# Start-up weight staging reordered by hidden chunk, start-up and final transposes spread over idle PSUM banks, and a finer-grained last group

A Trainium2 kernel in raw Bass, reviewed for correctness before it was run.

## The reference

~~~python
import numpy as np
import jax
import jax.numpy as jnp
def _softmax(x, axis=-1):
    return jax.nn.softmax(x, axis=axis)
def _gelu(x):
    return jax.nn.gelu(x, approximate=True)
def _silu(x):
    return jax.nn.silu(x)
def _sigmoid(x):
    return jax.nn.sigmoid(x)
def _layernorm(x, axis=-1, eps=1e-05):
    m = jnp.mean(x, axis=axis, keepdims=True)
    v = jnp.var(x, axis=axis, keepdims=True)
    return (x - m) / jnp.sqrt(v + eps)
def _scatter_add(tgt, idx, src, axis=0):
    return tgt.at[idx].add(src)
def _segment_sum(src, seg, n):
    return jax.ops.segment_sum(src, seg, n)
kernel_name = 'mk_cond_resid_d1_seqx_r2_372cbf'
def setup_inputs(seed: int=0):
    np.random.seed(seed)
    _w = jnp.asarray
    def _rec_inputs():
        import jax
        import jax.numpy as jnp
        _rk = jax.random.key(seed)
        x = -0.0003929 + 0.9999 * jax.random.normal(jax.random.fold_in(_rk, 1), (128, 128, 512), jnp.float32)
        _lenS = 128 - jax.random.randint(jax.random.fold_in(_rk, 7), (128,), 0, max(1, 128 // 4) + 1, jnp.int32)
        _lenS2 = 128 - jax.random.randint(jax.random.fold_in(_rk, 8), (128,), 0, max(1, 128 // 4) + 1, jnp.int32)
        cond_1024 = 0.00782532 + 1.00527 * jax.random.normal(jax.random.fold_in(_rk, 11), (128, 512), jnp.float32)
        return (x, cond_1024)
    x, cond_1024 = _rec_inputs()
    def _L0_cond_setup():
        import jax, jax.numpy as jnp
        import numpy as np
        EPS = 1e-08
        key = jax.random.key(seed)
        ks = jax.random.split(key, 8)
        B, S, D, H = (8, 1024, 512, 512)
        scale = 1.0 / np.sqrt(D)
        return {'input_seq': jax.random.normal(ks[0], (B, S, D), dtype=jnp.float32), 'initial_hidden': jax.random.normal(ks[1], (B, H), dtype=jnp.float32), 'W_f': jax.random.normal(ks[2], (H, D), dtype=jnp.float32) * scale, 'b_f': jnp.zeros((H,), dtype=jnp.float32), 'W_i': jax.random.normal(ks[3], (H, D), dtype=jnp.float32) * scale, 'b_i': jnp.zeros((H,), dtype=jnp.float32), 'W_h': jax.random.normal(ks[4], (H, D), dtype=jnp.float32) * scale, 'b_h': jnp.zeros((H,), dtype=jnp.float32)}
    _L0_cond_all = _L0_cond_setup()
    _L0_cond_in = {k: v for k, v in _L0_cond_all.items() if k in ('W_f', 'b_f', 'W_i', 'b_i', 'W_h', 'b_h')}
    del _L0_cond_all
    return {'x': x, 'cond_1024': cond_1024, 'L0_cond_W_f': _L0_cond_in['W_f'], 'L0_cond_b_f': _L0_cond_in['b_f'], 'L0_cond_W_i': _L0_cond_in['W_i'], 'L0_cond_b_i': _L0_cond_in['b_i'], 'L0_cond_W_h': _L0_cond_in['W_h'], 'L0_cond_b_h': _L0_cond_in['b_h']}
def reference(x, cond_1024, L0_cond_W_f, L0_cond_b_f, L0_cond_W_i, L0_cond_b_i, L0_cond_W_h, L0_cond_b_h):
    import jax
    import jax.numpy as jnp
    def _L0_cond_ref(input_seq, initial_hidden, W_f, b_f, W_i, b_i, W_h, b_h):
        import jax, jax.numpy as jnp
        import numpy as np
        EPS = 1e-08
        forget_gate = jax.nn.sigmoid(jnp.einsum('bsd,hd->bsh', input_seq, W_f) + b_f)
        input_gate = jax.nn.sigmoid(jnp.einsum('bsd,hd->bsh', input_seq, W_i) + b_i)
        gate_sum = forget_gate + input_gate + EPS
        forget_norm = forget_gate / gate_sum
        input_norm = input_gate / gate_sum
        candidate = jnp.einsum('bsd,hd->bsh', input_seq, W_h) + b_h
        new_info = input_norm * candidate
        log_ret = jnp.log(forget_norm + EPS)
        log_cumprod = jnp.cumsum(log_ret, axis=1)
        B, _, H = log_cumprod.shape
        padded = jnp.concatenate([jnp.zeros((B, 1, H), dtype=log_cumprod.dtype), log_cumprod], axis=1)
        scaling = jnp.exp(log_cumprod[:, -1:, :] - padded[:, :-1, :])
        hidden = jnp.cumsum(scaling * new_info, axis=1)
        hidden = hidden + jnp.exp(log_cumprod) * initial_hidden[:, None, :]
        return hidden
    x = x + _L0_cond_ref(x, cond_1024, L0_cond_W_f, L0_cond_b_f, L0_cond_W_i, L0_cond_b_i, L0_cond_W_h, L0_cond_b_h)
    return x
_drawn_inputs = setup_inputs
def setup_inputs(seed=0):
    import zlib
    import numpy as np
    out = dict(_drawn_inputs(seed))
    spreads = {'L0_cond_b_f': (0.0, 2.0), 'L0_cond_b_i': (0.0, 2.0), 'L0_cond_b_h': (0.0, 2.0)}
    factors = {'L0_cond_W_f': 3.734, 'L0_cond_W_i': 3.713}
    for name, (base, spread) in spreads.items():
        noise = np.random.default_rng([zlib.crc32(name.encode()), seed]).standard_normal(out[name].shape)
        drawn = base * np.exp(spread * noise) if base else spread * noise
        out[name] = jnp.asarray(drawn.astype(out[name].dtype))
    for name, factor in factors.items():
        out[name] = (out[name] * factor).astype(out[name].dtype)
    return out
~~~

## The kernel before

This version passed the check below.

~~~python
from contextlib import ExitStack
import concourse.bass as bass
from concourse import mybir
P = 128
F32 = mybir.dt.float32
F32R = mybir.dt.float32r
ALU = mybir.AluOpType
ACT = mybir.ActivationFunctionType
BATCH, TIME, DIM = 128, 128, 512
HIDDEN = 512
GB = 4
GROUPS = BATCH // GB
TOK = GB * TIME
KC = DIM // P
HC = HIDDEN // P
PAD = TIME + 1
SLOTS = 4
EPS = 1e-8
FORGET, INPUT, CAND = range(3)
assert TIME == P and TOK == 512 and GROUPS % SLOTS == 0 and KC == HC == GB == 4
def build(nc, x, cond, w_f, b_f, w_i, b_i, w_h, b_h, out):
    ctx = ExitStack()
    with ctx:
        def sb(name, shape, dt=F32):
            return ctx.enter_context(nc.sbuf_tensor(name, shape, dt))
        def bank(name):
            return ctx.enter_context(nc.psum_tensor(name, [P, TOK], F32))
        def sem(name):
            return ctx.enter_context(nc.semaphore(name))
        x_tile = [sb(f"x_tile{s}", [P, GB, DIM]) for s in range(SLOTS)]
        xt_high = [sb(f"xt_high{s}", [P, KC, TOK], F32R) for s in range(2)]
        xt_low = [sb(f"xt_low{s}", [P, KC, TOK], F32R) for s in range(2)]
        wt_high = sb("wt_high", [P, 3, KC, HIDDEN], F32R)
        wt_low = sb("wt_low", [P, 3, KC, HIDDEN], F32R)
        forget = sb("forget", [P, HC, TOK])
        inp = sb("inp", [P, HC, TOK])
        norm = sb("norm", [P, HC, TOK])
        info = sb("info", [P, HC, TOK])
        log_ret = sb("log_ret", [P, HC, GB * PAD])
        cum_log = sb("cum_log", [P, HC, GB * PAD])
        decay = sb("decay", [P, HC, TOK])
        scaled = sb("scaled", [P, HC, TOK])
        keep_pad = sb("keep_pad", [P, GB * PAD])
        keep = sb("keep", [P, TOK])
        ident = sb("ident", [P, P])
        eps = sb("eps", [P, 1])
        cond_rows = sb("cond_rows", [BATCH, HIDDEN])
        cond_t = sb("cond_t", [P, HC, BATCH])
        cond_group = sb("cond_group", [P, HC, GB])
        bias_rows = sb("bias_rows", [3 * HC, P])
        bias = sb("bias", [P, 3 * HC])
        last_decay = x_tile[GROUPS % SLOTS]
        w_rows = [forget, inp, norm]
        logit_bank = [[bank(f"logits{s}_{k}") for k in range(3)] for s in range(2)]
        xt_bank = bank("xt_bank")
        ht_bank = bank("ht_bank")
        w_banks = [*logit_bank[1], ht_bank]
        x_loaded = [sem(f"x_loaded{s}") for s in range(SLOTS)]
        stored = [sem(f"stored{s}") for s in range(SLOTS)]
        last_stored = [sem(f"last_stored{b}") for b in range(GB)]
        w_loaded = [sem(f"w_loaded{k}") for k in range(3)]
        small_loaded = [sem("bias_loaded"), sem("cond_loaded")]
        consts_zeroed = sem("consts_zeroed")
        ident_ready = sem("ident_ready")
        consts_ready = sem("consts_ready")
        small_transposed = sem("small_transposed")
        small_ready = sem("small_ready")
        w_transposed = sem("w_transposed")
        w_high_ready = sem("w_high_ready")
        w_low_ready = sem("w_low_ready")
        xt_ready = sem("xt_ready")
        x_high_ready = sem("x_high_ready")
        x_low_ready = sem("x_low_ready")
        logits_ready = [sem(f"logits_ready{k}") for k in range(3)]
        forget_ready = sem("forget_ready")
        input_ready = sem("input_ready")
        gate_sum_ready = sem("gate_sum_ready")
        cand_gated = sem("cand_gated")
        log_sum_ready = sem("log_sum_ready")
        recip_ready = sem("recip_ready")
        forget_normed = sem("forget_normed")
        info_ready = sem("info_ready")
        log_ret_ready = sem("log_ret_ready")
        cum_log_ready = sem("cum_log_ready")
        scaling_ready = sem("scaling_ready")
        cond_group_ready = sem("cond_group_ready")
        info_scaled = sem("info_scaled")
        info_summed = sem("info_summed")
        hidden_ready = sem("hidden_ready")
        ht_ready = sem("ht_ready")
        out_ready = sem("out_ready")
        def quarters(it, k, more=0):
            return it * (4 * SLOTS) + (4 * k + more)
        def decay_of(last_group):
            return last_decay if last_group else decay
        def seg(t, h):
            return t[:, h, :].rearrange("p (b s) -> p b s", s=PAD)
        block = ctx.enter_context(nc.Block())
        @block.sync
        def _(sp):
            def load(it, k):
                s = k % SLOTS
                first = it * (SLOTS * GB) + k * GB
                sp.dma_start(
                    x_tile[s][:, :, :], x[bass.ds(first, GB), :, :].rearrange("b s d -> s b d")
                ).then_inc(x_loaded[s], 16)
            def store(it, k):
                s = k % SLOTS
                first = it * (SLOTS * GB) + k * GB
                sp.wait_ge(out_ready, quarters(it, k, 4))
                sp.dma_start(
                    out[bass.ds(first, GB), :, :].rearrange("b s d -> s b d"), x_tile[s][:, :, :]
                ).then_inc(stored[s], 16)
            def store_last(it, k):
                for b in range(GB):
                    sp.wait_ge(out_ready, quarters(it, k, b + 1))
                    sp.dma_start(
                        out[GB * (it * SLOTS + k) + b, :, :], x_tile[k % SLOTS][:, b, :]
                    ).then_inc(last_stored[b], 16)
            def period(it, k, more):
                store(it, k - 1)
                if more:
                    sp.wait_ge(stored[(k - 1) % SLOTS], it * 16 + 16 * ((k - 1) // SLOTS + 1))
                    load(it, k + SLOTS - 1)
            def load_weights(kind, w):
                sp.dma_start(
                    w_rows[kind][:, :, :], w.rearrange("(c p) d -> p c d", p=P)
                ).then_inc(w_loaded[kind], 16)
            load_weights(FORGET, w_f)
            load(0, 0)
            load_weights(INPUT, w_i)
            for k, b in enumerate((b_f, b_i, b_h)):
                sp.dma_start(
                    bias_rows[k * HC : (k + 1) * HC, :], b.rearrange("(c p) -> c p", p=P)
                ).then_inc(small_loaded[0], 16)
            load_weights(CAND, w_h)
            sp.dma_start(cond_rows[:, :], cond).then_inc(small_loaded[1], 16)
            for k in range(1, SLOTS):
                load(0, k)
            with sp.Fori(0, GROUPS // SLOTS - 1) as it:
                for k in range(1, SLOTS + 1):
                    period(it, k, True)
            for k in range(1, SLOTS):
                period(GROUPS // SLOTS - 1, k, False)
            store_last(GROUPS // SLOTS - 1, SLOTS - 1)
            for s in range(SLOTS):
                sp.wait_ge(stored[s], 16 * (GROUPS // SLOTS - (s == SLOTS - 1)))
            for b in range(GB):
                sp.wait_ge(last_stored[b], 16)
        @block.gpsimd
        def _(pool):
            nc.gpsimd.memset(ident[:, :], 0.0).then_inc(consts_zeroed, 1)
            pool.wait_ge(consts_zeroed, 1)
            nc.gpsimd.affine_select(
                out=ident[:, :], in_=ident[:, :], compare_op=ALU.not_equal, fill=1.0,
                base=0, pattern=[[-1, P]], channel_multiplier=1,
            ).then_inc(ident_ready, 1)
            def sum_gates(it, k, h, first=False):
                pool.wait_ge(input_ready, quarters(it, k, h + 1))
                if not first:
                    pool.wait_ge(info_ready, quarters(it, k, h - 3))
                nc.gpsimd.tensor_tensor(
                    norm[:, h, :], forget[:, h, :], inp[:, h, :], ALU.add
                ).then_inc(gate_sum_ready, 1)
            def take_cond(it, k, first=False):
                if first:
                    pool.wait_ge(small_ready, 2)
                else:
                    pool.wait_ge(hidden_ready, quarters(it, k))
                nc.gpsimd.tensor_copy(
                    cond_group[:, :, :], cond_t[:, :, bass.ds(it * (SLOTS * GB) + k * GB, GB)]
                ).then_inc(cond_group_ready, 1)
            def period(it, k, first=False):
                sum_gates(it, k, 0, first)
                sum_gates(it, k, 1, first)
                take_cond(it, k, first)
                sum_gates(it, k, 2, first)
                sum_gates(it, k, 3, first)
            period(0, 0, first=True)
            with pool.Fori(0, GROUPS // SLOTS - 1) as it:
                for k in range(1, SLOTS + 1):
                    period(it, k)
            for k in range(1, SLOTS):
                period(GROUPS // SLOTS - 1, k)
        @block.scalar
        def _(act):
            def split_high(it, k, c):
                act.wait_ge(xt_ready, quarters(it, k, c + 1))
                nc.scalar.copy(xt_high[k % 2][:, c, :], xt_bank[:, :]).then_inc(x_high_ready, 1)
            def recurrence(it, k, split, chunks=range(HC), last_group=False):
                decay = decay_of(last_group)
                nc.scalar.preload_act_table_set("natural_log_exp_and_others")
                for h in chunks:
                    act.wait_ge(gate_sum_ready, quarters(it, k, h + 1))
                    nc.scalar.activation(
                        norm[:, h, :], norm[:, h, :], ACT.Ln, bias=eps[:, 0:1]
                    ).then_inc(log_sum_ready, 1)
                for h in chunks:
                    act.wait_ge(log_sum_ready, quarters(it, k, h + 1))
                    nc.scalar.activation(
                        norm[:, h, :], norm[:, h, :], ACT.Exp, scale=-1.0
                    ).then_inc(recip_ready, 1)
                if split:
                    split_high(it, k + 2, 0)
                for h in chunks:
                    act.wait_ge(forget_normed, quarters(it, k, h + 1))
                    nc.scalar.activation(
                        seg(log_ret, h)[:, :, 1:PAD],
                        forget[:, h, :].rearrange("p (b s) -> p b s", s=TIME),
                        ACT.Ln, bias=eps[:, 0:1],
                    ).then_inc(log_ret_ready, 1)
                if last_group:
                    act.wait_ge(hidden_ready, quarters(it, k))
                    act.wait_ge(stored[GROUPS % SLOTS], 16 * (GROUPS // SLOTS))
                else:
                    act.wait_ge(ht_ready, quarters(it, k))
                for h in chunks:
                    act.wait_ge(cum_log_ready, quarters(it, k, h + 1))
                    cum = seg(cum_log, h)
                    nc.scalar.activation(
                        decay[:, h, :].rearrange("p (b s) -> p b s", s=TIME), cum[:, :, 1:PAD], ACT.Exp
                    )
                    for b in range(GB):
                        last = nc.scalar.activation(
                            scaled[:, h, b * TIME : (b + 1) * TIME], cum[:, b, 0:TIME],
                            ACT.Exp, bias=cum[:, b, TIME:PAD], scale=-1.0,
                        )
                    last.then_inc(scaling_ready, 1)
                if split:
                    split_high(it, k + 2, 1)
            def gates(it, k, split, chunks=range(HC)):
                nc.scalar.preload_act_table_set("sigmoid_and_others")
                for h in chunks:
                    for kind, gate, ready in ((FORGET, forget, forget_ready), (INPUT, inp, input_ready)):
                        act.wait_ge(logits_ready[kind], quarters(it, k, h + 1))
                        nc.scalar.activation(
                            gate[:, h, :], logit_bank[h % 2][kind][:, :], ACT.Sigmoid,
                            bias=bias[:, kind * HC + h : kind * HC + h + 1],
                        ).then_inc(ready, 1)
                    if split and h in (1, 2):
                        split_high(it, k + 1, h + 1)
            def weights_high(kind):
                for n in range(kind * KC, (kind + 1) * KC):
                    act.wait_ge(w_transposed, n + 1)
                    nc.scalar.copy(
                        wt_high[:, kind, n % KC, :], w_banks[n % len(w_banks)][:, :]
                    ).then_inc(w_high_ready, 1)
            weights_high(FORGET)
            for c in range(KC):
                split_high(0, 0, c)
            weights_high(INPUT)
            act.wait_ge(small_transposed, 1)
            nc.scalar.copy(bias[:, :], logit_bank[0][INPUT][:, 0 : 3 * HC]).then_inc(small_ready, 1)
            weights_high(CAND)
            act.wait_ge(small_transposed, 2)
            nc.scalar.copy(cond_t[:, :, :], logit_bank[0][CAND][:, :]).then_inc(small_ready, 1)
            for c in range(2):
                split_high(0, 1, c)
            act.wait_ge(small_ready, 1)
            act.wait_ge(consts_ready, 4)
            act.wait_ge(w_transposed, 3 * KC)
            gates(0, 0, True)
            with act.Fori(0, GROUPS // SLOTS - 1) as it:
                for k in range(1, SLOTS + 1):
                    recurrence(it, k - 1, True)
                    gates(it, k, True)
            last_it = GROUPS // SLOTS - 1
            for k in range(1, SLOTS - 1):
                recurrence(last_it, k - 1, True)
                gates(last_it, k, True)
            recurrence(last_it, SLOTS - 2, False)
            for chunks in ((0, 1), (2, 3)):
                gates(last_it, SLOTS - 1, False, chunks)
                recurrence(last_it, SLOTS - 1, False, chunks, last_group=True)
        @block.vector
        def _(dve):
            def split_low(it, k, c):
                dve.wait_ge(x_high_ready, quarters(it, k, c + 1))
                nc.vector.tensor_tensor(
                    xt_low[k % 2][:, c, :], xt_bank[:, :], xt_high[k % 2][:, c, :].bitcast(F32),
                    ALU.subtract,
                ).then_inc(x_low_ready, 1)
            def gate_candidate(it, k, h):
                dve.wait_ge(input_ready, quarters(it, k, h + 1))
                dve.wait_ge(logits_ready[CAND], quarters(it, k, h + 1))
                nc.vector.scalar_tensor_tensor(
                    info[:, h, :], logit_bank[h % 2][CAND][:, :],
                    bias[:, CAND * HC + h : CAND * HC + h + 1], inp[:, h, :], ALU.add, ALU.mult,
                ).then_inc(cand_gated, 1)
            def norm_forget(it, k, h):
                dve.wait_ge(recip_ready, quarters(it, k, h + 1))
                nc.vector.tensor_tensor(
                    forget[:, h, :], forget[:, h, :], norm[:, h, :], ALU.mult
                ).then_inc(forget_normed, 1)
            def norm_info(it, k, h):
                dve.wait_ge(cand_gated, quarters(it, k, h + 1))
                nc.vector.tensor_tensor(
                    info[:, h, :], info[:, h, :], norm[:, h, :], ALU.mult
                ).then_inc(info_ready, 1)
            def sum_logs(it, k, h):
                dve.wait_ge(log_ret_ready, quarters(it, k, h + 1))
                nc.vector.tensor_tensor_scan(
                    cum_log[:, h, :], keep_pad[:, :], log_ret[:, h, :], 0.0, ALU.mult, ALU.add
                ).then_inc(cum_log_ready, 1)
            def scale_info(it, k, h):
                dve.wait_ge(scaling_ready, quarters(it, k, h + 1))
                dve.wait_ge(info_ready, quarters(it, k, h + 1))
                nc.vector.tensor_tensor(
                    info[:, h, :], info[:, h, :], scaled[:, h, :], ALU.mult
                ).then_inc(info_scaled, 1)
            def sum_info(it, k, h):
                dve.wait_ge(info_scaled, quarters(it, k, h + 1))
                nc.vector.tensor_tensor_scan(
                    scaled[:, h, :], keep[:, :], info[:, h, :], 0.0, ALU.mult, ALU.add
                ).then_inc(info_summed, 1)
            def add_initial(it, k, h, last_group=False):
                decay = decay_of(last_group)
                dve.wait_ge(info_summed, quarters(it, k, h + 1))
                for b in range(GB):
                    t = slice(b * TIME, (b + 1) * TIME)
                    last = nc.vector.scalar_tensor_tensor(
                        decay[:, h, t], decay[:, h, t], cond_group[:, h, b : b + 1],
                        scaled[:, h, t], ALU.mult, ALU.add,
                    )
                last.then_inc(hidden_ready, 1)
            def add_x(it, k, b):
                dve.wait_ge(ht_ready, quarters(it, k, b + 1))
                nc.vector.tensor_tensor(
                    x_tile[k % SLOTS][:, b, :], ht_bank[:, :], x_tile[k % SLOTS][:, b, :], ALU.add
                ).then_inc(out_ready, 1)
            def period(it, k, split=True, last=False):
                for h in range(HC):
                    norm_forget(it, k - 1, h)
                if split:
                    split_low(it, k + 1, 0)
                for h in range(HC):
                    norm_info(it, k - 1, h)
                    sum_logs(it, k - 1, h)
                dve.wait_ge(cond_group_ready, it * SLOTS + k)
                scale_info(it, k - 1, 0)
                scale_info(it, k - 1, 1)
                sum_info(it, k - 1, 0)
                sum_info(it, k - 1, 1)
                add_initial(it, k - 1, 0)
                scale_info(it, k - 1, 2)
                add_initial(it, k - 1, 1)
                sum_info(it, k - 1, 2)
                scale_info(it, k - 1, 3)
                if split:
                    split_low(it, k + 1, 1)
                gate_candidate(it, k, 0)
                gate_candidate(it, k, 1)
                sum_info(it, k - 1, 3)
                add_initial(it, k - 1, 2)
                add_initial(it, k - 1, 3)
                if last:
                    half_recurrence(it, k, (0, 1))
                if split:
                    split_low(it, k + 1, 2)
                gate_candidate(it, k, 2)
                add_x(it, k - 1, 0)
                if split:
                    split_low(it, k + 1, 3)
                add_x(it, k - 1, 1)
                add_x(it, k - 1, 2)
                gate_candidate(it, k, 3)
                add_x(it, k - 1, 3)
            def half_recurrence(it, k, chunks):
                for h in chunks:
                    norm_forget(it, k, h)
                for h in chunks:
                    norm_info(it, k, h)
                    sum_logs(it, k, h)
                dve.wait_ge(cond_group_ready, it * SLOTS + (k + 1))
                for h in chunks:
                    scale_info(it, k, h)
                for h in chunks:
                    sum_info(it, k, h)
                for h in chunks:
                    add_initial(it, k, h, last_group=True)
            nc.vector.memset(keep_pad[:, :], 1.0).then_inc(consts_ready, 1)
            nc.vector.memset(keep[:, :], 1.0).then_inc(consts_ready, 1)
            nc.vector.memset(eps[:, :], EPS).then_inc(consts_ready, 1)
            nc.vector.memset(
                log_ret[:, :, :].rearrange("p h (b s) -> p (h b) s", s=PAD)[:, :, 0:1], 0.0
            ).then_inc(consts_ready, 1)
            dve.wait_ge(consts_ready, 2)
            nc.vector.memset(
                keep_pad[:, :].rearrange("p (b s) -> p b s", s=PAD)[:, :, 0:1], 0.0
            ).then_inc(consts_ready, 1)
            nc.vector.memset(
                keep[:, :].rearrange("p (b s) -> p b s", s=TIME)[:, :, 0:1], 0.0
            ).then_inc(consts_ready, 1)
            def weights_low(kind):
                for n in range(kind * KC, (kind + 1) * KC):
                    dve.wait_ge(w_high_ready, n + 1)
                    w = (slice(None), kind, n % KC)
                    nc.vector.tensor_tensor(
                        wt_low[w], w_banks[n % len(w_banks)][:, :], wt_high[w].bitcast(F32),
                        ALU.subtract,
                    ).then_inc(w_low_ready, 1)
            weights_low(FORGET)
            for c in range(KC):
                split_low(0, 0, c)
            weights_low(INPUT)
            weights_low(CAND)
            for c in range(2):
                split_low(0, 1, c)
            dve.wait_ge(consts_ready, 6)
            dve.wait_ge(small_ready, 1)
            gate_candidate(0, 0, 0)
            gate_candidate(0, 0, 1)
            split_low(0, 1, 2)
            gate_candidate(0, 0, 2)
            split_low(0, 1, 3)
            gate_candidate(0, 0, 3)
            with dve.Fori(0, GROUPS // SLOTS - 1) as it:
                for k in range(1, SLOTS + 1):
                    period(it, k)
            last_it = GROUPS // SLOTS - 1
            period(last_it, 1)
            period(last_it, 2)
            period(last_it, 3, split=False, last=True)
            half_recurrence(last_it, SLOTS - 1, (2, 3))
            for b in range(GB):
                add_x(last_it, SLOTS - 1, b)
        @block.tensor
        def _(pe):
            def transpose_x(it, k, c):
                if c == 0:
                    pe.wait_ge(x_loaded[k % SLOTS], it * 16 + 16 * (k // SLOTS + 1))
                if k or c:
                    pe.wait_ge(x_low_ready, quarters(it, k, c))
                for b in range(GB):
                    last = nc.tensor.transpose(
                        xt_bank[:, b * TIME : (b + 1) * TIME],
                        x_tile[k % SLOTS][:, b, c * P : (c + 1) * P], ident[:, :],
                    )
                last.then_inc(xt_ready, 1)
            def transpose_hidden(it, k, b, last_group=False):
                decay = decay_of(last_group)
                if b == 0:
                    pe.wait_ge(hidden_ready, quarters(it, k, HC))
                if b:
                    pe.wait_ge(out_ready, quarters(it, k, b))
                for h in range(HC):
                    last = nc.tensor.transpose(
                        ht_bank[:, h * P : (h + 1) * P],
                        decay[:, h, b * TIME : (b + 1) * TIME], ident[:, :],
                    )
                last.then_inc(ht_ready, 1)
            def project(it, k, h, kind, first=False):
                if h == 0 and kind == FORGET:
                    pe.wait_ge(x_low_ready, quarters(it, k, KC))
                if first and h == 0:
                    pe.wait_ge(w_low_ready, KC * (kind + 1))
                if first and h == 1:
                    pe.wait_ge(w_low_ready, 3 * KC)
                if not first or h >= 2:
                    freed = (forget_ready, input_ready, cand_gated)[kind]
                    pe.wait_ge(freed, quarters(it, k, h - 1))
                high, low = xt_high[k % 2], xt_low[k % 2]
                units = slice(h * P, (h + 1) * P)
                for c in range(KC):
                    for n, (w, xt) in enumerate(((wt_high, high), (wt_high, low), (wt_low, high))):
                        last = nc.tensor.matmul(
                            logit_bank[h % 2][kind][:, :], w[:, kind, c, units], xt[:, c, :],
                            start=c == 0 and n == 0, stop=c == KC - 1 and n == 2,
                        )
                last.then_inc(logits_ready[kind], 1)
            def period(it, k, split=True):
                for h in range(HC):
                    project(it, k, h, FORGET)
                    if split:
                        transpose_x(it, k + 1, h)
                    if h == 3:
                        transpose_hidden(it, k - 1, 1)
                    project(it, k, h, INPUT)
                    if h == 3:
                        transpose_hidden(it, k - 1, 2)
                    project(it, k, h, CAND)
                    if h >= 2:
                        transpose_hidden(it, k - 1, 0 if h == 2 else 3)
            def transpose_weights(kind):
                pe.wait_ge(w_loaded[kind], 16)
                for n in range(kind * KC, (kind + 1) * KC):
                    if n >= len(w_banks):
                        pe.wait_ge(w_low_ready, n - len(w_banks) + 1)
                    for h in range(HC):
                        last = nc.tensor.transpose(
                            w_banks[n % len(w_banks)][:, h * P : (h + 1) * P],
                            w_rows[kind][:, h, n % KC * P : (n % KC + 1) * P], ident[:, :],
                        )
                    last.then_inc(w_transposed, 1)
            pe.wait_ge(ident_ready, 1)
            transpose_weights(FORGET)
            for c in range(KC):
                transpose_x(0, 0, c)
            transpose_weights(INPUT)
            pe.wait_ge(small_loaded[0], 48)
            nc.tensor.transpose(
                logit_bank[0][INPUT][:, 0 : 3 * HC], bias_rows[:, :], ident[0 : 3 * HC, 0 : 3 * HC]
            ).then_inc(small_transposed, 1)
            project(0, 0, 0, FORGET, first=True)
            transpose_weights(CAND)
            pe.wait_ge(small_loaded[1], 16)
            for h in range(HC):
                last = nc.tensor.transpose(
                    logit_bank[0][CAND][:, h * BATCH : (h + 1) * BATCH],
                    cond_rows[:, h * P : (h + 1) * P], ident[:, :],
                )
            last.then_inc(small_transposed, 1)
            pe.wait_ge(small_ready, 1)
            project(0, 0, 0, INPUT, first=True)
            transpose_x(0, 1, 0)
            pe.wait_ge(small_ready, 2)
            project(0, 0, 0, CAND, first=True)
            for h in range(1, HC):
                project(0, 0, h, FORGET, first=True)
                transpose_x(0, 1, h)
                project(0, 0, h, INPUT, first=True)
                project(0, 0, h, CAND, first=True)
            with pe.Fori(0, GROUPS // SLOTS - 1) as it:
                for k in range(1, SLOTS + 1):
                    period(it, k)
            last_it = GROUPS // SLOTS - 1
            for k in range(1, SLOTS):
                period(last_it, k, split=k < SLOTS - 1)
            for b in range(GB):
                transpose_hidden(last_it, SLOTS - 1, b, last_group=True)
_INS = ["x", "cond_1024", "L0_cond_W_f", "L0_cond_b_f", "L0_cond_W_i", "L0_cond_b_i", "L0_cond_W_h", "L0_cond_b_h"]
def kernel(**inputs):
    import numpy as _np
    import concourse.bacc as _bacc
    from concourse import mybir as _mybir
    from concourse.bass_utils import run_bass_kernel_spmd as _run
    nc = _bacc.Bacc("TRN2", target_bir_lowering=False, num_devices=1)
    arrays, args = {}, []
    for name in _INS:
        a = _np.ascontiguousarray(inputs[name])
        arrays[f"in_{name}_dram"] = a
        args.append(nc.dram_tensor(f"in_{name}_dram", a.shape, _mybir.dt.from_np(a.dtype), kind="ExternalInput").ap())
    args.append(nc.dram_tensor("out_0_dram", (BATCH, TIME, DIM), F32, kind="ExternalOutput").ap())
    build(nc, *args)
    r = _run(nc, [arrays], core_ids=[0])
    return r.results[0]["out_0_dram"]
~~~

## The change

The kernel's two ends are shortened while the steady loop stays as it was. At the start, weights are loaded, transposed and split by 128-unit hidden chunk across all three gates, so the first projections need the split weights of one chunk instead of a whole matrix. The four transposes of the first x group go to four different banks. At the end, the last group's recurrence runs in chunks (0,1), (2), (3) interleaved with the previous group's output adds, and its four output transposes use four banks that no longer hold logits.

~~~diff
--- before.py
+++ after.py
@@ -54,12 +54,14 @@
         logit_bank = [[bank(f"logits{s}_{k}") for k in range(3)] for s in range(2)]
         xt_bank = bank("xt_bank")
         ht_bank = bank("ht_bank")
         w_banks = [*logit_bank[1], ht_bank]
+        first_banks = [xt_bank, *logit_bank[0]]
+        last_banks = [ht_bank, *logit_bank[0]]
         x_loaded = [sem(f"x_loaded{s}") for s in range(SLOTS)]
         stored = [sem(f"stored{s}") for s in range(SLOTS)]
         last_stored = [sem(f"last_stored{b}") for b in range(GB)]
-        w_loaded = [sem(f"w_loaded{k}") for k in range(3)]
+        w_loaded = [sem(f"w_loaded{h}") for h in range(HC)]
         small_loaded = [sem("bias_loaded"), sem("cond_loaded")]
         consts_zeroed = sem("consts_zeroed")
         ident_ready = sem("ident_ready")
         consts_ready = sem("consts_ready")
@@ -121,20 +123,21 @@
                 store(it, k - 1)
                 if more:
                     sp.wait_ge(stored[(k - 1) % SLOTS], it * 16 + 16 * ((k - 1) // SLOTS + 1))
                     load(it, k + SLOTS - 1)
-            def load_weights(kind, w):
-                sp.dma_start(
-                    w_rows[kind][:, :, :], w.rearrange("(c p) d -> p c d", p=P)
-                ).then_inc(w_loaded[kind], 16)
-            load_weights(FORGET, w_f)
+            def load_weights(h):
+                for rows, w in zip(w_rows, (w_f, w_i, w_h)):
+                    sp.dma_start(
+                        rows[:, h, :], w[h * P : (h + 1) * P, :]
+                    ).then_inc(w_loaded[h], 16)
+            load_weights(0)
             load(0, 0)
-            load_weights(INPUT, w_i)
             for k, b in enumerate((b_f, b_i, b_h)):
                 sp.dma_start(
                     bias_rows[k * HC : (k + 1) * HC, :], b.rearrange("(c p) -> c p", p=P)
                 ).then_inc(small_loaded[0], 16)
-            load_weights(CAND, w_h)
+            for h in range(1, HC):
+                load_weights(h)
             sp.dma_start(cond_rows[:, :], cond).then_inc(small_loaded[1], 16)
             for k in range(1, SLOTS):
                 load(0, k)
             with sp.Fori(0, GROUPS // SLOTS - 1) as it:
@@ -183,11 +186,11 @@
             for k in range(1, SLOTS):
                 period(GROUPS // SLOTS - 1, k)
         @block.scalar
         def _(act):
-            def split_high(it, k, c):
+            def split_high(it, k, c, source=xt_bank):
                 act.wait_ge(xt_ready, quarters(it, k, c + 1))
-                nc.scalar.copy(xt_high[k % 2][:, c, :], xt_bank[:, :]).then_inc(x_high_ready, 1)
+                nc.scalar.copy(xt_high[k % 2][:, c, :], source[:, :]).then_inc(x_high_ready, 1)
             def recurrence(it, k, split, chunks=range(HC), last_group=False):
                 decay = decay_of(last_group)
                 nc.scalar.preload_act_table_set("natural_log_exp_and_others")
                 for h in chunks:
@@ -238,28 +241,31 @@
                             bias=bias[:, kind * HC + h : kind * HC + h + 1],
                         ).then_inc(ready, 1)
                     if split and h in (1, 2):
                         split_high(it, k + 1, h + 1)
-            def weights_high(kind):
-                for n in range(kind * KC, (kind + 1) * KC):
+            def weights_high(h):
+                for kind in range(3):
+                    n = 3 * h + kind
                     act.wait_ge(w_transposed, n + 1)
                     nc.scalar.copy(
-                        wt_high[:, kind, n % KC, :], w_banks[n % len(w_banks)][:, :]
+                        wt_high[:, kind, :, h * P : (h + 1) * P],
+                        w_banks[n % len(w_banks)][:, :].rearrange("p (c u) -> p c u", u=P),
                     ).then_inc(w_high_ready, 1)
-            weights_high(FORGET)
+            weights_high(0)
             for c in range(KC):
-                split_high(0, 0, c)
-            weights_high(INPUT)
+                split_high(0, 0, c, first_banks[c])
+            weights_high(1)
             act.wait_ge(small_transposed, 1)
-            nc.scalar.copy(bias[:, :], logit_bank[0][INPUT][:, 0 : 3 * HC]).then_inc(small_ready, 1)
-            weights_high(CAND)
+            nc.scalar.copy(bias[:, :], logit_bank[0][CAND][:, 0 : 3 * HC]).then_inc(small_ready, 1)
+            weights_high(2)
+            weights_high(3)
             act.wait_ge(small_transposed, 2)
-            nc.scalar.copy(cond_t[:, :, :], logit_bank[0][CAND][:, :]).then_inc(small_ready, 1)
+            nc.scalar.copy(cond_t[:, :, :], xt_bank[:, :]).then_inc(small_ready, 1)
             for c in range(2):
                 split_high(0, 1, c)
             act.wait_ge(small_ready, 1)
             act.wait_ge(consts_ready, 4)
-            act.wait_ge(w_transposed, 3 * KC)
+            act.wait_ge(w_transposed, 3 * HC)
             gates(0, 0, True)
             with act.Fori(0, GROUPS // SLOTS - 1) as it:
                 for k in range(1, SLOTS + 1):
                     recurrence(it, k - 1, True)
@@ -268,17 +274,17 @@
             for k in range(1, SLOTS - 1):
                 recurrence(last_it, k - 1, True)
                 gates(last_it, k, True)
             recurrence(last_it, SLOTS - 2, False)
-            for chunks in ((0, 1), (2, 3)):
+            for chunks in ((0, 1), (2,), (3,)):
                 gates(last_it, SLOTS - 1, False, chunks)
                 recurrence(last_it, SLOTS - 1, False, chunks, last_group=True)
         @block.vector
         def _(dve):
-            def split_low(it, k, c):
+            def split_low(it, k, c, source=xt_bank):
                 dve.wait_ge(x_high_ready, quarters(it, k, c + 1))
                 nc.vector.tensor_tensor(
-                    xt_low[k % 2][:, c, :], xt_bank[:, :], xt_high[k % 2][:, c, :].bitcast(F32),
+                    xt_low[k % 2][:, c, :], source[:, :], xt_high[k % 2][:, c, :].bitcast(F32),
                     ALU.subtract,
                 ).then_inc(x_low_ready, 1)
             def gate_candidate(it, k, h):
                 dve.wait_ge(input_ready, quarters(it, k, h + 1))
@@ -322,12 +328,12 @@
                         decay[:, h, t], decay[:, h, t], cond_group[:, h, b : b + 1],
                         scaled[:, h, t], ALU.mult, ALU.add,
                     )
                 last.then_inc(hidden_ready, 1)
-            def add_x(it, k, b):
+            def add_x(it, k, b, source=ht_bank):
                 dve.wait_ge(ht_ready, quarters(it, k, b + 1))
                 nc.vector.tensor_tensor(
-                    x_tile[k % SLOTS][:, b, :], ht_bank[:, :], x_tile[k % SLOTS][:, b, :], ALU.add
+                    x_tile[k % SLOTS][:, b, :], source[:, :], x_tile[k % SLOTS][:, b, :], ALU.add
                 ).then_inc(out_ready, 1)
             def period(it, k, split=True, last=False):
                 for h in range(HC):
                     norm_forget(it, k - 1, h)
@@ -353,9 +359,21 @@
                 sum_info(it, k - 1, 3)
                 add_initial(it, k - 1, 2)
                 add_initial(it, k - 1, 3)
                 if last:
-                    half_recurrence(it, k, (0, 1))
+                    last_norms(it, k, (0, 1))
+                    add_x(it, k - 1, 0)
+                    last_sums(it, k, (0, 1))
+                    add_x(it, k - 1, 1)
+                    gate_candidate(it, k, 2)
+                    last_initials(it, k, (0, 1))
+                    add_x(it, k - 1, 2)
+                    last_norms(it, k, (2,))
+                    last_sums(it, k, (2,))
+                    last_initials(it, k, (2,))
+                    gate_candidate(it, k, 3)
+                    add_x(it, k - 1, 3)
+                    return
                 if split:
                     split_low(it, k + 1, 2)
                 gate_candidate(it, k, 2)
                 add_x(it, k - 1, 0)
@@ -364,19 +382,21 @@
                 add_x(it, k - 1, 1)
                 add_x(it, k - 1, 2)
                 gate_candidate(it, k, 3)
                 add_x(it, k - 1, 3)
-            def half_recurrence(it, k, chunks):
+            def last_norms(it, k, chunks):
                 for h in chunks:
                     norm_forget(it, k, h)
                 for h in chunks:
                     norm_info(it, k, h)
                     sum_logs(it, k, h)
+            def last_sums(it, k, chunks):
+                for h in chunks:
+                    scale_info(it, k, h)
+                for h in chunks:
+                    sum_info(it, k, h)
+            def last_initials(it, k, chunks):
                 dve.wait_ge(cond_group_ready, it * SLOTS + (k + 1))
-                for h in chunks:
-                    scale_info(it, k, h)
-                for h in chunks:
-                    sum_info(it, k, h)
                 for h in chunks:
                     add_initial(it, k, h, last_group=True)
             nc.vector.memset(keep_pad[:, :], 1.0).then_inc(consts_ready, 1)
             nc.vector.memset(keep[:, :], 1.0).then_inc(consts_ready, 1)
@@ -390,21 +410,22 @@
             ).then_inc(consts_ready, 1)
             nc.vector.memset(
                 keep[:, :].rearrange("p (b s) -> p b s", s=TIME)[:, :, 0:1], 0.0
             ).then_inc(consts_ready, 1)
-            def weights_low(kind):
-                for n in range(kind * KC, (kind + 1) * KC):
+            def weights_low(h):
+                for kind in range(3):
+                    n = 3 * h + kind
                     dve.wait_ge(w_high_ready, n + 1)
-                    w = (slice(None), kind, n % KC)
+                    w = (slice(None), kind, slice(None), slice(h * P, (h + 1) * P))
                     nc.vector.tensor_tensor(
-                        wt_low[w], w_banks[n % len(w_banks)][:, :], wt_high[w].bitcast(F32),
-                        ALU.subtract,
+                        wt_low[w], w_banks[n % len(w_banks)][:, :].rearrange("p (c u) -> p c u", u=P),
+                        wt_high[w].bitcast(F32), ALU.subtract,
                     ).then_inc(w_low_ready, 1)
-            weights_low(FORGET)
+            weights_low(0)
             for c in range(KC):
-                split_low(0, 0, c)
-            weights_low(INPUT)
-            weights_low(CAND)
+                split_low(0, 0, c, first_banks[c])
+            for h in range(1, HC):
+                weights_low(h)
             for c in range(2):
                 split_low(0, 1, c)
             dve.wait_ge(consts_ready, 6)
             dve.wait_ge(small_ready, 1)
@@ -420,43 +441,46 @@
             last_it = GROUPS // SLOTS - 1
             period(last_it, 1)
             period(last_it, 2)
             period(last_it, 3, split=False, last=True)
-            half_recurrence(last_it, SLOTS - 1, (2, 3))
+            last_norms(last_it, SLOTS - 1, (3,))
+            last_sums(last_it, SLOTS - 1, (3,))
+            last_initials(last_it, SLOTS - 1, (3,))
             for b in range(GB):
-                add_x(last_it, SLOTS - 1, b)
+                add_x(last_it, SLOTS - 1, b, last_banks[b])
         @block.tensor
         def _(pe):
-            def transpose_x(it, k, c):
+            def transpose_x(it, k, c, into=xt_bank):
                 if c == 0:
                     pe.wait_ge(x_loaded[k % SLOTS], it * 16 + 16 * (k // SLOTS + 1))
-                if k or c:
+                if k:
                     pe.wait_ge(x_low_ready, quarters(it, k, c))
                 for b in range(GB):
                     last = nc.tensor.transpose(
-                        xt_bank[:, b * TIME : (b + 1) * TIME],
+                        into[:, b * TIME : (b + 1) * TIME],
                         x_tile[k % SLOTS][:, b, c * P : (c + 1) * P], ident[:, :],
                     )
                 last.then_inc(xt_ready, 1)
             def transpose_hidden(it, k, b, last_group=False):
                 decay = decay_of(last_group)
+                into = last_banks[b] if last_group else ht_bank
                 if b == 0:
                     pe.wait_ge(hidden_ready, quarters(it, k, HC))
-                if b:
+                if b and not last_group:
                     pe.wait_ge(out_ready, quarters(it, k, b))
                 for h in range(HC):
                     last = nc.tensor.transpose(
-                        ht_bank[:, h * P : (h + 1) * P],
+                        into[:, h * P : (h + 1) * P],
                         decay[:, h, b * TIME : (b + 1) * TIME], ident[:, :],
                     )
                 last.then_inc(ht_ready, 1)
             def project(it, k, h, kind, first=False):
                 if h == 0 and kind == FORGET:
                     pe.wait_ge(x_low_ready, quarters(it, k, KC))
                 if first and h == 0:
-                    pe.wait_ge(w_low_ready, KC * (kind + 1))
+                    pe.wait_ge(w_low_ready, kind + 1)
                 if first and h == 1:
-                    pe.wait_ge(w_low_ready, 3 * KC)
+                    pe.wait_ge(w_low_ready, 3 * HC)
                 if not first or h >= 2:
                     freed = (forget_ready, input_ready, cand_gated)[kind]
                     pe.wait_ge(freed, quarters(it, k, h - 1))
                 high, low = xt_high[k % 2], xt_low[k % 2]
@@ -480,42 +504,45 @@
                         transpose_hidden(it, k - 1, 2)
                     project(it, k, h, CAND)
                     if h >= 2:
                         transpose_hidden(it, k - 1, 0 if h == 2 else 3)
-            def transpose_weights(kind):
-                pe.wait_ge(w_loaded[kind], 16)
-                for n in range(kind * KC, (kind + 1) * KC):
+            def transpose_weights(h):
+                pe.wait_ge(w_loaded[h], 48)
+                for kind in range(3):
+                    n = 3 * h + kind
                     if n >= len(w_banks):
                         pe.wait_ge(w_low_ready, n - len(w_banks) + 1)
-                    for h in range(HC):
+                    for c in range(KC):
                         last = nc.tensor.transpose(
-                            w_banks[n % len(w_banks)][:, h * P : (h + 1) * P],
-                            w_rows[kind][:, h, n % KC * P : (n % KC + 1) * P], ident[:, :],
+                            w_banks[n % len(w_banks)][:, c * P : (c + 1) * P],
+                            w_rows[kind][:, h, c * P : (c + 1) * P], ident[:, :],
                         )
                     last.then_inc(w_transposed, 1)
             pe.wait_ge(ident_ready, 1)
-            transpose_weights(FORGET)
+            transpose_weights(0)
             for c in range(KC):
-                transpose_x(0, 0, c)
-            transpose_weights(INPUT)
+                transpose_x(0, 0, c, first_banks[c])
+            transpose_weights(1)
+            pe.wait_ge(x_low_ready, KC)
             pe.wait_ge(small_loaded[0], 48)
             nc.tensor.transpose(
-                logit_bank[0][INPUT][:, 0 : 3 * HC], bias_rows[:, :], ident[0 : 3 * HC, 0 : 3 * HC]
+                logit_bank[0][CAND][:, 0 : 3 * HC], bias_rows[:, :], ident[0 : 3 * HC, 0 : 3 * HC]
             ).then_inc(small_transposed, 1)
             project(0, 0, 0, FORGET, first=True)
-            transpose_weights(CAND)
+            transpose_weights(2)
+            project(0, 0, 0, INPUT, first=True)
+            transpose_weights(3)
             pe.wait_ge(small_loaded[1], 16)
             for h in range(HC):
                 last = nc.tensor.transpose(
-                    logit_bank[0][CAND][:, h * BATCH : (h + 1) * BATCH],
+                    xt_bank[:, h * BATCH : (h + 1) * BATCH],
                     cond_rows[:, h * P : (h + 1) * P], ident[:, :],
                 )
             last.then_inc(small_transposed, 1)
             pe.wait_ge(small_ready, 1)
-            project(0, 0, 0, INPUT, first=True)
+            project(0, 0, 0, CAND, first=True)
+            pe.wait_ge(small_ready, 2)
             transpose_x(0, 1, 0)
-            pe.wait_ge(small_ready, 2)
-            project(0, 0, 0, CAND, first=True)
             for h in range(1, HC):
                 project(0, 0, h, FORGET, first=True)
                 transpose_x(0, 1, h)
                 project(0, 0, h, INPUT, first=True)
~~~

## The check

The check is the build for the chip, then a run in the instruction-level simulator with its race detector on. The run must end, and the outputs must be finite and agree with the reference within bounds. The ways it can end:

A. it passes
B. a data race: two accesses to the same memory (SBUF, PSUM or DRAM) that nothing orders, a PSUM bank conflict among them
C. a semaphore race: a wait that different increments can meet, or an increment or clear that is not ordered with a wait and can change what the wait sees
D. deadlock or hang: instructions wait on each other for ever, whether the build finds the cycle, the simulator stops, or the run times out
E. NaN or inf turns up in an output or on the way
F. wrong values: finite, but they differ from the reference by more than the check allows
G. a read of memory that was never written or still holds another tile's data, or an access out of bounds
H. the build refuses the kernel: no space, an operand or instruction that the hardware rules do not allow, or a check of the builder such as low-precision accumulation
I. the chip stops the program with an error

## The review, before the run

**Weight staging.** Each `w_loaded[h]` gets three DMAs of 16, and `pe.wait_ge(w_loaded[h], 48)` needs all of them. Transpose n = 3h+kind uses `w_banks[n % 4]`, and n ≥ 4 waits `w_low_ready` n−3. That is the DVE read of n−4, which itself follows the ACT read through `w_high_ready`. The layout agrees: column c*128+u of the bank is W[h*128+u, c*128+j], stored at `wt_high[j, kind, c, h*128+u]`, which is what `project` reads through `units`.

**First projections.** At h=0, `w_low_ready` ≥ kind+1 covers exactly n = kind. At h=1 the wait is 12, which also frees `logit_bank[1]` and `ht_bank` from weight duty.

**Staging rows.** `forget`, `inp` and `norm` hold raw weights until ACT passes `w_transposed` ≥ 12. Pool writes `norm` only after `input_ready`, so it is later still.

**First x group.** The wait for c > 0 is dropped at k = 0, but the targets are four distinct, unused banks. `pe.wait_ge(x_low_ready, KC)` stands before any of them is reused. The bias transpose goes into `logit_bank[0][CAND]`, and `small_ready` ≥ 1 precedes the candidate projection there. The cond transpose goes into `xt_bank`, and `small_ready` ≥ 2 precedes `transpose_x(0, 1, 0)`. Loop calls have k ≥ 2, so they keep their wait.

**Start-up deadlock.** PE needs `w_low_ready` 1 and 2 in chunk 1, 3 to 5 in chunk 2, and 6 to 8 in chunk 3. ACT and DVE use the same chunk order, with x after chunk 0. ACT's bias copy needs only PE work that precedes chunk 2. No cycle appears.

**Last group, waits** (it=7, group 3, counters 124 to 128). After `add_initial(2,3)`, `hidden_ready` is 124, which releases `take_cond` and ACT's last-group wait.
- DVE `add_x(2,0)` needs the transpose after candidate chunk 2, which needs only `cand_gated` 125, already given.
- `add_x(2,1)` needs forget chunk 3 issued, hence `forget_ready` 126 from ACT's first pair.
- `gate_candidate(3,2)` needs ACT's sigmoid of chunk 2, which follows the recurrence of (0,1). DVE has already supplied `sum_logs` for both.
- `add_x(2,2)` needs `input_ready` 126 and `out_ready` 122; both hold.
- `gate_candidate(3,3)` needs input chunk 3, which PE issues after the transpose gated by `add_x(2,0)`, and candidate chunk 3, issued after the one gated by `add_x(2,1)`.
- `add_x(2,3)` needs `out_ready` 123 from `add_x(2,2)`.

Every counter still rises in chunk order, so no wait is met by the wrong increment.

**Moved cond wait.** `cond_group_ready` ≥ 32 now follows the sums, but only `add_initial` reads `cond_group`. The total is 1+28+3 = 32.

**Final banks.** The transposes wait `hidden_ready` 128. In DVE order this follows `add_x(2,3)` on `ht_bank` and `gate_candidate(3,2)`. Through `input_ready` and `recip_ready` it also follows ACT's chunk-2 reads of `logit_bank[0]`. The four outputs use four banks, so dropping the `out_ready` wait is safe. Each `add_x` reads its own `last_banks[b]` after `ht_ready`.

**Buffers in the tail.** `last_decay` is `x_tile[0]`, written after `stored[0]` ≥ 128, which is all eight stores. `scaled` is rewritten after `hidden_ready` 124. `norm` is guarded by `info_ready`. `info` is reused in DVE order after `info_summed`.

**Build and numerics.** The new operands have two free dimensions and a unit inner step, the bitcast is same-size, and there are about 50 semaphores. Arithmetic is unchanged.

**Least trust.** `wt_high[:, kind, :, h * P : (h + 1) * P]` is written while PE reads another h of the same kind. The bytes are disjoint but interleaved in stride. Only a detector that compares bounding ranges would object.

A 88%, B 5%, C 1%, D 2%, E 0.5%, F 1%, G 0.5%, H 1.5%, I 0.5%.
Forecast: A.

## The result

The version passed the check.

## Which parts matter

Each of these was run through the same check:

- the change without its part at lines 187 to 272 (from `def split_high(it, k, c):`) of the kernel before: read memory that it had not written, or went out of bounds ("RuntimeError: Attempt to read data for sbuf tensor wt_high (id: 14) accessed memory that's partially uninitialized")
- the change without its part at lines 484 to 517 (from `def transpose_weights(kind):`) of the kernel before: failed with a semaphore race ("SemaphoreRace: PE (I-1896) waits for semaphore $112 w_loaded0 >= 16, which can be met by SP (I-52) (incremented it to 16) and also by SP (I-54) (incremented it to 48): on hardware the wait may pass after either.")

## Why

The version passed the whole check. The two runs with a part left out failed in the start-up, though the first part also holds ACT's chunk order for the last group. The rest is argued from the code.

**Weight loads.** `load_weights(h)` issues three DMAs that each add 16 to `w_loaded[h]`, with no wait between them. Only the full total shows that all three have landed, so PE waits `pe.wait_ge(w_loaded[h], 48)`. With the old `transpose_weights` part kept, the check reported that `w_loaded0 >= 16` "can be met by SP (I-52) (incremented it to 16) and also by SP (I-54) (incremented it to 48)". That wait tells nothing about which gate's rows are in SBUF.

**Chunk order across engines.** PE, ACT and DVE must all number weight transposes as n = 3h+kind and give a bank the same meaning. ACT writes `wt_high[:, kind, :, h * P : (h + 1) * P]` and DVE reads that slice back after `w_high_ready` n+1.

With the old ACT part kept, ACT's first write is `wt_high[:, 0, 0, :]`. DVE's first read covers all four c for units 0 to 127, so three quarters of it are unwritten. The check stopped with `wt_high` "partially uninitialized". The message does not name the reader; by code order, this DVE subtract is the first instruction that reads `wt_high`.

**Unordered neighbours in `wt_high`.** The first forget projection reads units 0 to 127 while ACT and DVE may be writing later chunks of the same rows. The bytes are disjoint, and the race detector accepted it.

**First x group.** `transpose_x` now waits on `x_low_ready` only when k is nonzero. That is safe because the four calls for k = 0 use four different banks of `first_banks`.

The bias transpose then reuses `logit_bank[0][CAND]`, which held x chunk 3. Before it, chunk 1's weight transposes wait only for `w_loaded[1]` 48 and for `w_low_ready` 1 and 2; DVE signals these two counts before any x split. The explicit `pe.wait_ge(x_low_ready, KC)` is therefore what protects that bank. Without it, PE could overwrite chunk 3 before ACT and DVE read it (not run).

**Cond transpose.** It now shares `xt_bank` with the x transposes, so `pe.wait_ge(small_ready, 2)` moved ahead of `transpose_x(0, 1, 0)`. In the old order that transpose would wait for `x_loaded[1]` and `x_low_ready` 4, neither of which follows ACT's copy of cond, and could overwrite cond before ACT copies it (not run).

**Last group.** The final transposes drop their `out_ready` wait because they use four banks of `last_banks`, and `add_x` receives the same bank by index. They still wait for `hidden_ready` 128.

In DVE order, the increment to 128 follows `add_x(2,3)`, the last read of `ht_bank` for the group before. It also follows `gate_candidate(3,2)`, the last read of logits from `logit_bank[0][CAND]`. It depends on `scaling_ready` 128, which in ACT order comes after the chunk-2 sigmoids that read the other two banks. Keeping one bank while dropping the wait would have raced (not run).

**Tail progress.** ACT runs (0,1), (2), (3), and DVE feeds them in that order. PE's chunk-3 projections need `forget_ready`, `input_ready` and `cand_gated` 126, all given before DVE waits on `add_x(2,1)`. So no cycle forms.

The evidence does not test the tail or the bank spreading separately, and it shows no time gained.

## On a chip

No run on a chip is shown, so neither the speed-up nor the float32r rounding of the high/low split is measured there. The waits for 48 rest on the DMA page of the Trainium skill: each DMA completion adds 16 in total, and an intermediate value does not tell which bytes have landed. The PSUM page says that two engines on one bank and quadrant at the same time raise an error on the chip. The code's waits order the banks that changed hands, but only the simulator has confirmed this.

## The review in hindsight

The forecast was right. The deciding steps were following n = 3h+kind across the three engines and checking that the wait for 48 on `w_loaded[h]` needs all three DMAs; the two runs with a part left out failed at just these points. The trace of the last group with counters 124 to 128 answered the deadlock question for the tail by numbers.

The place named as least trusted, the interleaved `wt_high` slices, gave no trouble: the detector did not object to disjoint strided bytes.

One step was thin. "stands before any of them is reused" is true, but the review did not say that the bias transpose is the access that depends on `pe.wait_ge(x_low_ready, KC)`, since `project(0, 0, 0, FORGET, first=True)` carries its own wait for `x_low_ready` 4.

## What to carry to other kernels

When one load becomes several DMAs on one semaphore, raise the wait to the full total; the run with the old wait of 16 failed as a semaphore race. When the order or layout of staged pieces changes, check that every engine that counts those pieces changed with it. The run in which one engine kept the old order read unwritten memory, although by the code the reader's wait on `w_high_ready` was met.
